# Self-attention start-up reordered: finer-grained key and query hand-offs, a later value bias-add, and earlier MoE weight splitting

A Trainium2 kernel in raw Bass, reviewed for correctness before it was run.

## The reference

~~~python
import numpy as np
import jax
import jax.numpy as jnp
def _softmax(x, axis=-1):
    return jax.nn.softmax(x, axis=axis)
def _gelu(x):
    return jax.nn.gelu(x, approximate=True)
def _silu(x):
    return jax.nn.silu(x)
def _sigmoid(x):
    return jax.nn.sigmoid(x)
def _layernorm(x, axis=-1, eps=1e-05):
    m = jnp.mean(x, axis=axis, keepdims=True)
    v = jnp.var(x, axis=axis, keepdims=True)
    return (x - m) / jnp.sqrt(v + eps)
def _scatter_add(tgt, idx, src, axis=0):
    return tgt.at[idx].add(src)
def _segment_sum(src, seg, n):
    return jax.ops.segment_sum(src, seg, n)
kernel_name = 'mk_perceiver_d1_seqx_r8_101271'
def setup_inputs(seed: int=0):
    np.random.seed(seed)
    _w = jnp.asarray
    def _rec_inputs():
        import jax
        import jax.numpy as jnp
        _rk = jax.random.key(seed)
        x = -0.0003929 + 0.9999 * jax.random.normal(jax.random.fold_in(_rk, 1), (2, 128, 256), jnp.float32)
        _lenS = 128 - jax.random.randint(jax.random.fold_in(_rk, 7), (2,), 0, max(1, 128 // 4) + 1, jnp.int32)
        _lenS2 = 2048 - jax.random.randint(jax.random.fold_in(_rk, 8), (2,), 0, max(1, 2048 // 4) + 1, jnp.int32)
        _ctx_2048P = jax.random.normal(jax.random.fold_in(_rk, 11), (2, 16, 256), jnp.float32)
        _ctx_2048c = jax.random.dirichlet(jax.random.fold_in(_rk, 511), 0.3 * jnp.ones((16,), jnp.float32), (2, 2048))
        _ctx_2048t = jnp.einsum('bsk,bkd->bsd', _ctx_2048c, _ctx_2048P)
        _ctx_2048t = _ctx_2048t * jax.lax.rsqrt(jnp.mean(jnp.square(_ctx_2048t)) + 1e-12) * 0.953939
        ctx_2048 = -0.000514642 + 1.00011 * (_ctx_2048t + 0.3 * jax.random.normal(jax.random.fold_in(_rk, 611), (2, 2048, 256), jnp.float32))
        return (x, ctx_2048)
    x, ctx_2048 = _rec_inputs()
    def _L0_xattn_setup():
        import jax, jax.numpy as jnp
        import numpy as np
        DIM = 256
        NHEADS = 32
        HEAD_DIM = DIM // NHEADS
        EPS = 1e-06
        def _rmsnorm(t):
            return t * jax.lax.rsqrt(jnp.mean(t * t, axis=-1, keepdims=True) + EPS)
        key = jax.random.key(seed)
        kx, kc, kq, kk, kv = jax.random.split(key, 5)
        x = jax.random.normal(kx, (2, 512, DIM), dtype=jnp.float32)
        context = jax.random.normal(kc, (2, 64, DIM), dtype=jnp.float32)
        std = 0.02
        Wq = jax.random.normal(kq, (DIM, DIM), dtype=jnp.float32) * std
        Wk = jax.random.normal(kk, (DIM, DIM), dtype=jnp.float32) * std
        Wv = jax.random.normal(kv, (DIM, DIM), dtype=jnp.float32) * std
        return {'x': x, 'context': context, 'Wq': Wq, 'Wk': Wk, 'Wv': Wv}
    _L0_xattn_all = _L0_xattn_setup()
    _L0_xattn_in = {k: v for k, v in _L0_xattn_all.items() if k in ('Wq', 'Wk', 'Wv')}
    del _L0_xattn_all
    def _L0_attn_setup():
        import jax, jax.numpy as jnp
        import numpy as np
        EMB = 256
        HEADS = 16
        key = jax.random.key(seed)
        k_x, k_wqkv, k_bqkv, k_wo, k_bo = jax.random.split(key, 5)
        B, S, E = (2, 256, EMB)
        x = jax.random.normal(k_x, (B, S, E), dtype=jnp.float32)
        W_qkv = jax.random.normal(k_wqkv, (E, 3 * E), dtype=jnp.float32) * 0.02
        b_qkv = jax.random.normal(k_bqkv, (3 * E,), dtype=jnp.float32) * 0.02
        W_out = jax.random.normal(k_wo, (E, E), dtype=jnp.float32) * 0.02
        b_out = jax.random.normal(k_bo, (E,), dtype=jnp.float32) * 0.02
        return {'x': x, 'W_qkv': W_qkv, 'b_qkv': b_qkv, 'W_out': W_out, 'b_out': b_out}
    _L0_attn_all = _L0_attn_setup()
    _L0_attn_in = {k: v for k, v in _L0_attn_all.items() if k in ('W_qkv', 'b_qkv', 'W_out', 'b_out')}
    del _L0_attn_all
    def _L0_ffn_setup():
        import jax, jax.numpy as jnp
        import numpy as np
        HIDDEN = 256
        FFN = 176
        N_EXPERTS = 64
        TOP_K = 6
        N_SHARED = 2
        SHARED_FFN = FFN * N_SHARED
        ROUTED_SCALING = 1.0
        EPS = 1e-20
        def _moe_forward(x, gate_w, w_gate_up, w_down, ws_gate_up, ws_down):
            T = x.shape[0]
            logits = jnp.einsum('th,eh->te', x.astype(jnp.float32), gate_w.astype(jnp.float32))
            scores = jax.nn.softmax(logits, axis=-1)
            topk_w, topk_ids = jax.lax.top_k(scores, TOP_K)
            topk_w = topk_w / (jnp.sum(topk_w, axis=-1, keepdims=True) + EPS)
            topk_w = topk_w * ROUTED_SCALING
            comb = jnp.zeros((T, N_EXPERTS), dtype=x.dtype)
            comb = comb.at[jnp.arange(T)[:, None], topk_ids].add(topk_w.astype(x.dtype))
            gu = jnp.einsum('th,efh->tef', x, w_gate_up)
            g, u = (gu[..., :FFN], gu[..., FFN:])
            act = jax.nn.silu(g) * u
            act = act * comb[:, :, None]
            routed = jnp.einsum('tef,ehf->th', act, w_down)
            sgu = jnp.einsum('th,fh->tf', x, ws_gate_up)
            sg, su = (sgu[..., :SHARED_FFN], sgu[..., SHARED_FFN:])
            shared = jnp.einsum('tf,hf->th', jax.nn.silu(sg) * su, ws_down)
            return routed + shared
        key = jax.random.key(seed)
        k0, k1, k2, k3, k4, k5 = jax.random.split(key, 6)
        hidden_states = jax.random.normal(k0, (1, 32, HIDDEN), dtype=jnp.float32)
        gate_w = jax.random.normal(k1, (N_EXPERTS, HIDDEN), dtype=jnp.float32) * 0.05
        w_gate_up = jax.random.normal(k2, (N_EXPERTS, 2 * FFN, HIDDEN), dtype=jnp.float32) * 0.02
        w_down = jax.random.normal(k3, (N_EXPERTS, HIDDEN, FFN), dtype=jnp.float32) * 0.02
        ws_gate_up = jax.random.normal(k4, (2 * SHARED_FFN, HIDDEN), dtype=jnp.float32) * 0.02
        ws_down = jax.random.normal(k5, (HIDDEN, SHARED_FFN), dtype=jnp.float32) * 0.02
        return {'hidden_states': hidden_states, 'gate_w': gate_w, 'w_gate_up': w_gate_up, 'w_down': w_down, 'ws_gate_up': ws_gate_up, 'ws_down': ws_down}
    _L0_ffn_all = _L0_ffn_setup()
    _L0_ffn_in = {k: v for k, v in _L0_ffn_all.items() if k in ('gate_w', 'w_gate_up', 'w_down', 'ws_gate_up', 'ws_down')}
    del _L0_ffn_all
    return {'x': x, 'ctx_2048': ctx_2048, 'L0_xattn_Wq': _L0_xattn_in['Wq'], 'L0_xattn_Wk': _L0_xattn_in['Wk'], 'L0_xattn_Wv': _L0_xattn_in['Wv'], 'L0_attn_W_qkv': _L0_attn_in['W_qkv'], 'L0_attn_b_qkv': _L0_attn_in['b_qkv'], 'L0_attn_W_out': _L0_attn_in['W_out'], 'L0_attn_b_out': _L0_attn_in['b_out'], 'L0_ffn_gate_w': _L0_ffn_in['gate_w'], 'L0_ffn_w_gate_up': _L0_ffn_in['w_gate_up'], 'L0_ffn_w_down': _L0_ffn_in['w_down'], 'L0_ffn_ws_gate_up': _L0_ffn_in['ws_gate_up'], 'L0_ffn_ws_down': _L0_ffn_in['ws_down']}
def reference(x, ctx_2048, L0_xattn_Wq, L0_xattn_Wk, L0_xattn_Wv, L0_attn_W_qkv, L0_attn_b_qkv, L0_attn_W_out, L0_attn_b_out, L0_ffn_gate_w, L0_ffn_w_gate_up, L0_ffn_w_down, L0_ffn_ws_gate_up, L0_ffn_ws_down):
    import jax
    import jax.numpy as jnp
    def _L0_xattn_ref(x, context, Wq, Wk, Wv):
        import jax, jax.numpy as jnp
        import numpy as np
        DIM = 256
        NHEADS = 32
        HEAD_DIM = DIM // NHEADS
        EPS = 1e-06
        def _rmsnorm(t):
            return t * jax.lax.rsqrt(jnp.mean(t * t, axis=-1, keepdims=True) + EPS)
        b, n, _ = x.shape
        m = context.shape[1]
        q = x @ Wq.T
        k_raw = context @ Wk.T
        v_raw = context @ Wv.T
        q = q.reshape(b, n, NHEADS, HEAD_DIM).transpose(0, 2, 1, 3)
        kv = jnp.concatenate([k_raw, v_raw], axis=-1)
        kv = kv.reshape(b, m, NHEADS, HEAD_DIM, 2)
        k = kv[..., 0].transpose(0, 2, 1, 3)
        v = kv[..., 1].transpose(0, 2, 1, 3)
        q = _rmsnorm(q)
        k = _rmsnorm(k)
        scale = HEAD_DIM ** (-0.5)
        scores = jnp.einsum('bhnd,bhmd->bhnm', q, k) * scale
        attn = jax.nn.softmax(scores, axis=-1)
        out = jnp.einsum('bhnm,bhmd->bhnd', attn, v)
        return out.transpose(0, 2, 1, 3).reshape(b, n, NHEADS * HEAD_DIM)
    def _L0_attn_ref(x, W_qkv, b_qkv, W_out, b_out):
        import jax, jax.numpy as jnp
        import numpy as np
        EMB = 256
        HEADS = 16
        B, S, E = x.shape
        H = HEADS
        dh = E // H
        qkv = x @ W_qkv + b_qkv
        qkv = qkv.reshape(B, S, H, 3 * dh).transpose(0, 2, 1, 3)
        q, k, v = jnp.split(qkv, 3, axis=-1)
        q = q / jnp.asarray(dh, q.dtype) ** 0.5
        scores = jnp.einsum('bhqd,bhkd->bhqk', q, k)
        weights = jax.nn.softmax(scores, axis=-1)
        attn = jnp.einsum('bhqk,bhkd->bhqd', weights, v)
        attn = attn.transpose(0, 2, 1, 3).reshape(B, S, E)
        return attn @ W_out + b_out
    def _L0_ffn_ref(hidden_states, gate_w, w_gate_up, w_down, ws_gate_up, ws_down):
        import jax, jax.numpy as jnp
        import numpy as np
        HIDDEN = 256
        FFN = 176
        N_EXPERTS = 64
        TOP_K = 6
        N_SHARED = 2
        SHARED_FFN = FFN * N_SHARED
        ROUTED_SCALING = 1.0
        EPS = 1e-20
        def _moe_forward(x, gate_w, w_gate_up, w_down, ws_gate_up, ws_down):
            T = x.shape[0]
            logits = jnp.einsum('th,eh->te', x.astype(jnp.float32), gate_w.astype(jnp.float32))
            scores = jax.nn.softmax(logits, axis=-1)
            topk_w, topk_ids = jax.lax.top_k(scores, TOP_K)
            topk_w = topk_w / (jnp.sum(topk_w, axis=-1, keepdims=True) + EPS)
            topk_w = topk_w * ROUTED_SCALING
            comb = jnp.zeros((T, N_EXPERTS), dtype=x.dtype)
            comb = comb.at[jnp.arange(T)[:, None], topk_ids].add(topk_w.astype(x.dtype))
            gu = jnp.einsum('th,efh->tef', x, w_gate_up)
            g, u = (gu[..., :FFN], gu[..., FFN:])
            act = jax.nn.silu(g) * u
            act = act * comb[:, :, None]
            routed = jnp.einsum('tef,ehf->th', act, w_down)
            sgu = jnp.einsum('th,fh->tf', x, ws_gate_up)
            sg, su = (sgu[..., :SHARED_FFN], sgu[..., SHARED_FFN:])
            shared = jnp.einsum('tf,hf->th', jax.nn.silu(sg) * su, ws_down)
            return routed + shared
        B, S, H = hidden_states.shape
        x = hidden_states.reshape(-1, H)
        out = _moe_forward(x, gate_w, w_gate_up, w_down, ws_gate_up, ws_down)
        return out.reshape(B, S, H)
    x = x + _L0_xattn_ref(_layernorm(x, axis=-1), ctx_2048, L0_xattn_Wq, L0_xattn_Wk, L0_xattn_Wv)
    x = x + _L0_attn_ref(_layernorm(x, axis=-1), L0_attn_W_qkv, L0_attn_b_qkv, L0_attn_W_out, L0_attn_b_out)
    x = x + _L0_ffn_ref(_layernorm(x, axis=-1), L0_ffn_gate_w, L0_ffn_w_gate_up, L0_ffn_w_down, L0_ffn_ws_gate_up, L0_ffn_ws_down)
    return x
_drawn_inputs = setup_inputs
def setup_inputs(seed=0):
    import zlib
    import numpy as np
    out = dict(_drawn_inputs(seed))
    spreads = {}
    factors = {'L0_attn_W_qkv': 2.924,
     'L0_attn_b_qkv': 8.0,
     'L0_attn_W_out': 2.696,
     'L0_attn_b_out': 2.956,
     'L0_ffn_gate_w': 7.936,
     'L0_ffn_w_gate_up': 6.595,
     'L0_ffn_w_down': 6.671,
     'L0_ffn_ws_gate_up': 2.882,
     'L0_ffn_ws_down': 2.871}
    for name, (base, spread) in spreads.items():
        noise = np.random.default_rng([zlib.crc32(name.encode()), seed]).standard_normal(out[name].shape)
        drawn = base * np.exp(spread * noise) if base else spread * noise
        out[name] = jnp.asarray(drawn.astype(out[name].dtype))
    for name, factor in factors.items():
        out[name] = (out[name] * factor).astype(out[name].dtype)
    return out
~~~

## The kernel before

This version passed the check below.

Parts that the change does not touch are left out, as marked.

~~~python
from contextlib import ExitStack
import concourse.bass as bass
from concourse import mybir
P = 128
B = 2
D = 256
KT = D // P
TOK = B * P
CTX = 2048
XH, XD = 32, 8
NG = XH // 4
CHUNKS = B * CTX // P
GRP = 4
GROUPS = CHUNKS // GRP
CPB = CTX // P
PAIRS = CPB // 2
VW = XD + 1
SH, SD = 16, 16
SQ = SH // 4
SVW = SD + 1
E, FFN, TOPK = 64, 176, 6
ROUTED_TILES = E * FFN // P
SHARED_TILES = 3
TILES = ROUTED_TILES + SHARED_TILES
TILE_W = 2 * KT * P + D
RING = 8
SLOTS = 4
LN_EPS, RMS_EPS, TOPK_EPS = 1e-5, 1e-6, 1e-20
QK_UP = 64.0
AV_DOWN = 2.0 ** -6
COMB_UP = 1024.0
W_UP = 64.0
X_UP = 16.0
ACT_UP = 16.0
CTX_UP = 16.0
WKV_UP = 64.0
SEED = 0.68 * 2.0 ** -65
ALU = mybir.AluOpType
ACT = mybir.ActivationFunctionType
AX = mybir.AxisListType.X
# ... lines 41 to 43 left out
UNITS = [(0, 0), (0, 1)]
# ... lines 45 to 66 left out
def perceiver(nc, x, ctxT, wq, wkv, wqk, wsv, bqk, bv, wout, bout, gate, moe, out):
    with ExitStack() as stack:
        def sb(name, shape, dt=F32):
            return stack.enter_context(nc.sbuf_tensor(name, shape, dt))
        def ps(name, shape, dt=F32):
            return stack.enter_context(nc.psum_tensor(name, shape, dt))
        def sem(name):
            return stack.enter_context(nc.semaphore(name))
# ... lines 75 to 113 left out
        HALVES = ((0, 0), (0, 1), (1, 0))
# ... lines 115 to 158 left out
        act_sb = room(2 * TOK).rearrange("p (u t) -> p u t", u=2)
        act_hl = room(SLOTS * TOK).bitcast(F16).rearrange("p (u two t) -> p u two t", u=SLOTS, two=2)
        xT_hl = room(KT * TOK).bitcast(F16).rearrange("p (two k t) -> p two k t", two=2, k=KT)
        w_hl = room(SLOTS * TILE_W).bitcast(F16).rearrange("p (s two n) -> p s two n", s=SLOTS, two=2)
        final = h
        x_in, wq_in, wkv_in, attn_in, y_out = (sem(n) for n in ("x_in", "wq_in", "wkv_in", "attn_in", "y_out"))
# ... lines 165 to 180 left out
        av_ready, av_taken, merged = sem("av_ready"), sem("av_taken"), sem("merged")
        qkv_ready, qT_ready, own_biased, sv_ready = (
            sem(n) for n in ("qkv_ready", "qT_ready", "own_biased", "sv_ready"))
        kbd_ready = [sem("kbd_ready0"), sem("kbd_ready1")]
        s_ready, s_topped, s_exp, p_turned, pT_ready, o_ready, o_out, o_back = (
            sem(n) for n in ("s_ready", "s_topped", "s_exp", "p_turned", "pT_ready", "o_ready", "o_out", "o_back"))
# ... lines 187 to 196 left out
        def _(sp):
# ... lines 198 to 203 left out
            load_ctx(1, 1)
            for dst, src in ((wqk_sb[:, :, :, :], wqk), (wsv_sb[:, :, :], wsv), (bqk_sb[:, :], bqk), (bv_sb[:, :], bv.partition_broadcast(P)),
                             (wout_sb[:, :, :], wout), (bout_sb[:, :], bout.partition_broadcast(P)), (gate_sb[:, :, :], gate)):
                sp.dma_start(dst, src).then_inc(attn_in, 16)
# ... lines 208 to 229 left out
        def _(pool):
# ... lines 231 to 238 left out
            nc.gpsimd.affine_select(out=own_rows[:, :], in_=own_rows[:, :], compare_op=ALU.is_ge, fill=0.0, base=0,
                                    pattern=[[-SD, P // SD]], channel_multiplier=1).then_inc(own_done, 1)
            pool.wait_ge(own_done, 2)
            nc.gpsimd.affine_select(out=own_rows[:, :], in_=own_rows[:, :], compare_op=ALU.is_ge, fill=0.0,
                                    base=SD - 1, pattern=[[SD, P // SD]], channel_multiplier=-1).then_inc(own_done, 1)
            pool.wait_ge(sums_ready, 2)
            nc.gpsimd.memset(q_stage[:, :, :], 0.0).then_inc(q_cleared, 1)
# ... lines 246 to 255 left out
        def _(pe):
# ... lines 257 to 269 left out
            def project(slot, grp, c):
# ... lines 271 to 274 left out
                for kt in range(KT):
                    for n, (ch, wh) in enumerate(HALVES):
                        at = kt * GRP * P + c * P
                        last = nc.tensor.matmul(pj[c % 2][:, :], ctx_hl[:, slot, ch, at:at + P], wkv_hl[:, wh, kt, :],
                                                start=(kt == 0 and n == 0), stop=(kt == KT - 1 and n == 2))
                last.then_inc(kv_ready, 1)
# ... lines 281 to 325 left out
            def scores(slot, cp):
                for half in range(2):
                    c = 2 * cp + half
                    last = nc.tensor.matmul(sc[cp % 2][:, half * 512:(half + 1) * 512],
                                            k_stage[:, slot, c * P:(c + 1) * P], q_stage[:, slot, :],
                                            start=True, stop=True)
                last.then_inc(scores_ready, 1)
            def weigh(slot, cp):
                for two in range(2):
                    for half in range(2):
                        j = 2 * two + half
                        last = nc.tensor.matmul(
                            pj[slot][32 * j:32 * j + 2 * VW, 0:2 * P],
                            v_stage[:, slot, 2 * cp + half, two * 2 * VW:(two + 1) * 2 * VW],
                            probs[:, cp % 4, half * 512 + two * 256:half * 512 + (two + 1) * 256],
                            start=(cp == 0), stop=(cp == PAIRS - 1), tile_position=(0, 32 * j), skip_group_check=True)
                if cp == PAIRS - 1:
# ... lines 343 to 355 left out
            def merge(b):
                for g in range(NG):
                    n = UNITS.index((b, g))
                    pe.wait_ge(av_taken, n + 1)
                    for ab in range(2):
                        for half in range(2):
                            last = nc.tensor.matmul(
                                (turn_bank, av)[b][:, (2 * g + ab) * 2 * VW:(2 * g + ab + 1) * 2 * VW],
                                av_hl[:, n, half, ab * P:(ab + 1) * P],
                                pick[:, ab, :, :].rearrange("p t d -> p (t d)"), start=(half == 0), stop=(half == 1))
                last.then_inc(merged, 1)
            pe.wait_ge(kv_taken, CHUNKS)
# ... lines 368 to 376 left out
            unit(2 * NG - 2, 0)
            merge(0)
            unit(2 * NG - 1, 1, more=False)
            merge(1)
            keep_warm(18)
            turn_h(2, h, h_ready, hT_turned)
            pe.wait_ge(hT_ready, 1)
            pe.wait_ge(attn_in, 7 * 16)
            for qk in (1, 0):
                for half in range(KT):
                    for kt in range(KT):
                        last = nc.tensor.matmul((self_q, self_k)[qk][half], wqk_sb[:, kt, KT * qk + half, :],
                                                hT[:, kt, :], start=(kt == 0), stop=(kt == KT - 1))
                    last.then_inc(qkv_ready, 1)
            for b in range(B):
                last = rows(pj[0], b, wsv_sb, D, at=b * D)
            last.then_inc(qkv_ready, 1)
            def self_bank(u):
                return sc[u // 2 % 2][:, u % 2 * 512:(u % 2 + 1) * 512]
            def self_scores(u):
                b, s = u // SQ, u % SQ
                if u in (0, SQ // 2):
                    pe.wait_ge(kbd_ready[u // 2], 1)
                if u >= 4:
                    pe.wait_ge(o_out, u - 3)
                nc.tensor.matmul(self_bank(u), qT[:, s // 2, b * P:(b + 1) * P],
                                 kbd[:, b, s // 2, s % 2 * 4:s % 2 * 4 + 4, :].rearrange("p j n -> p (j n)"),
                                 start=True, stop=True).then_inc(s_ready, 1)
            def self_turn(u):
                pe.wait_ge(s_exp, u + 1)
                if u >= 2:
                    pe.wait_ge(pT_ready, u - 1)
                for j in range(4):
                    last = nc.tensor.transpose(pj[u % 2][:, j * P:(j + 1) * P], sprob[:, u % 2, j * P:(j + 1) * P],
                                               ident[:, :])
                last.then_inc(p_turned, 1)
            def self_weigh(u):
                b, s = u // SQ, u % SQ
                if u == 0:
                    pe.wait_ge(sv_ready, 1)
                pe.wait_ge(pT_ready, u + 1)
                for j in range(4):
                    last = nc.tensor.matmul(self_bank(u)[32 * j:32 * j + SVW, 0:P], sv[:, b, 4 * s + j, :],
                                            sprobT[:, u % 2, j * P:(j + 1) * P], start=True, stop=True,
                                            tile_position=(0, 32 * j), skip_group_check=True)
                last.then_inc(o_ready, 1)
            def self_back(u):
                b, s = u // SQ, u % SQ
                pe.wait_ge(o_out, u + 1)
                nc.tensor.transpose((turn_bank, av)[b][:, s * P:(s + 1) * P], so[:, u % 2, :],
                                    ident[:, :]).then_inc(o_back, 1)
            units = B * SQ
            pe.wait_ge(qT_ready, 1)
            for u in range(2):
                self_scores(u)
            for u in range(units + 2):
                if u < units:
                    self_turn(u)
                if u >= 2:
                    self_back(u - 2)
                if u + 2 < units:
                    self_scores(u + 2)
                if 1 <= u <= units:
                    self_weigh(u - 1)
                if u >= units:
                    keep_warm(2, pj[0])
            keep_warm(3, pj[0])
            turn_h(1, h, o_norm, oT_turned)
            keep_warm(4, pj[0])
            pe.wait_ge(oT_ready, 1)
            for b in range(B):
                last = rows(pj[1], b, wout_sb, D, at=b * D)
            last.then_inc(y_ready, 1)
            keep_warm(20)
# ... lines 451 to 455 left out
            def up(s, t, routed=True):
                slot = s % SLOTS
                pe.wait_ge(wlo_ready, t + 1)
                bank = sc[slot // 2][:, slot % 2 * 512:(slot % 2 + 1) * 512]
# ... lines 460 to 466 left out
                if routed:
                    if not (isinstance(t, int) and t < 2):
                        pe.wait_ge(weighed, t - 1)
                    last = nc.tensor.matmul((turn_bank, av)[s % 2][:, 0:TOK], onehot[:, bass.ts(t - SHARED_TILES, P)],
                                            combT[:, :], start=True, stop=True)
                last.then_inc(up_ready, 1)
            def down(s, t):
                slot = s % SLOTS
                pe.wait_ge(alo_ready, t + 1)
                for b in range(B):
                    for n, (ah, wh) in enumerate(HALVES):
                        last = nc.tensor.matmul(pj[b][:, 0:D], act_hl[:, slot, ah, b * P:(b + 1) * P],
                                                w_hl[:, slot, wh, 2 * KT * P:TILE_W],
                                                start=(isinstance(t, int) and t == 0 and n == 0),
# ... lines 481 to 483 left out
            pe.wait_ge(xlo_ready, 1)
            for t in range(SHARED_TILES):
                up(t, t, False)
            down(0, 0)
# ... lines 488 to 496 left out
            down(1, 1)
            with pe.Fori(0, TILES // SLOTS - 1) as i:
                for s in range(SLOTS):
                    up(s, SLOTS * i + SLOTS + s)
                    down(s - 2, SLOTS * i + SLOTS + s - 2)
            for t in range(TILES // SLOTS * SLOTS, TILES):
                up(t, t)
                down(t - 2, t - 2)
# ... lines 505 to 507 left out
        def _(act):
            def take_kv(slot, grp, c):
                act.wait_ge(kv_ready, grp * GRP + c + 1)
                if c == 0 and not (isinstance(grp, int) and grp < 2):
                    act.wait_ge(normed, grp - 1)
                src, down = pj[c % 2], 1.0 / (CTX_UP * WKV_UP)
                nc.scalar.activation(ksq[:, slot, c * D:(c + 1) * D], src[:, 0:D], ACT.Square, scale=down)
                nc.scalar.activation(kraw[:, slot, c * D:(c + 1) * D], src[:, 0:D], ACT.Copy, scale=down)
# ... lines 516 to 576 left out
                for cp in range(PAIRS):
                    act.wait_ge(scores_ready, PAIRS * n + cp + 1)
                    nc.scalar.activation(probs[:, cp % 4, :], sc[cp % 2][:, :], ACT.Exp,
                                         scale=XD ** -0.5 / QK_UP ** 2).then_inc(probs_ready, 1)
                    if take_last_keys and 1 <= cp < GRP + 1:
                        take_keys(GROUPS - 1, cp - 1)
            exp_unit(0)
            exp_unit(1, take_last_keys=True)
            with act.Fori(1, NG) as i:
                for slot in range(2):
                    exp_unit(2 * i + slot)
            def split_hi(s, t, loads):
                slot = s % SLOTS
                act.wait_ge(moe_in[s % RING], loads)
                if not (isinstance(t, int) and t < SLOTS):
                    act.wait_ge(down_done, t - SLOTS + 1)
                nc.scalar.activation(w_hl[:, slot, 0, :], ring[:, s % RING, :], ACT.Copy, scale=W_UP).then_inc(whi_ready, 1)
            load_table(1, ACT.Sqrt)
            act.wait_ge(av_taken, 2 * NG)
            ln_roots(GROUPS + 3, B - 1, 1)
            load_table(2, ACT.Exp)
            for t in range(SHARED_TILES):
                split_hi(t, t, 16)
            act.wait_ge(qkv_ready, 2)
            act.wait_ge(own_biased, 1)
            for j in range(P // SD):
                last = nc.scalar.activation(kbd[:, :, 1, j, :], self_k[1].rearrange("p (b n) -> p b n", b=B),
                                            ACT.Identity, scale=own_rows[:, j:j + 1], bias=own_bias[:, j:j + 1])
            last.then_inc(kbd_ready[1], 1)
            units = B * SQ
            def self_exp(u):
                act.wait_ge(s_topped, u + 1)
                if u >= 2:
                    act.wait_ge(p_turned, u - 1)
                for j in range(4):
                    at = u % 2 * 512 + j * P
                    last = nc.scalar.activation(sprob[:, u % 2, j * P:(j + 1) * P], sc[u // 2 % 2][:, at:at + P],
                                                ACT.Exp, bias=less_top[:, 4 * u + j:4 * u + j + 1])
                last.then_inc(s_exp, 1)
            def self_out(u):
                act.wait_ge(o_ready, u + 1)
                if u >= 2:
                    act.wait_ge(o_back, u - 1)
# ... lines 620 to 626 left out
                    self_exp(u + 1)
                    if u + 2 == units:
                        load_table(3, ACT.Sqrt)
            ln_roots(GROUPS + 4, 0, B)
            load_table(4, ACT.Exp)
            act.wait_ge(hT_ready, 2)
            nc.scalar.activation(xT_hl[:, 0, :, :], hT[:, :, :], ACT.Copy, scale=X_UP).then_inc(xhi_ready, 1)
            act.wait_ge(logits_shifted, 1)
            nc.scalar.activation(comb[:, :, :], comb[:, :, :], ACT.Exp).then_inc(gate_exp, 1)
            def silu(s, t):
                act.wait_ge(up_ready, t + 1)
                if not (isinstance(t, int) and t < 2):
                    act.wait_ge(weighed, t - 1)
                slot = s % SLOTS
                nc.scalar.activation(sil[:, s % 2, :], sc[slot // 2][:, slot % 2 * 512:slot % 2 * 512 + TOK],
                                     ACT.Silu, scale=1.0 / (W_UP * X_UP)).then_inc(sil_ready, 1)
            def split_act_hi(s, t):
                act.wait_ge(weighed, t + 1)
                nc.scalar.activation(act_hl[:, s % SLOTS, 0, :], act_sb[:, s % 2, :], ACT.Copy).then_inc(ahi_ready, 1)
            for t in range(RING + 2):
                silu(t, t)
                if t + 2 >= SHARED_TILES:
                    split_hi(t + 2, t + 2, 16 * (1 + (t + 2) // RING))
                split_act_hi(t, t)
            with act.Fori(1, TILES // RING - 1) as i:
                for s in range(2, 2 + RING):
                    silu(s, RING * i + s)
                    split_hi(s + 2, RING * i + s + 2, 16 * i + 16 * (1 + (s + 2) // RING))
                    split_act_hi(s, RING * i + s)
            for t in range((TILES // RING - 1) * RING + 2, TILES):
                silu(t, t)
                if t + 2 < TILES:
                    split_hi(t + 2, t + 2, 16 * (1 + (t + 2) // RING))
                split_act_hi(t, t)
        @block.vector
        def _(dve):
            step = Steps(dve, dve_step)
            v = nc.vector
            def newton_step(n):
                h_, t_, y_ = (a[:, 0:n] for a in (rs_h, rs_t, rs_y))
                for c in range(n):
                    step(v.scalar_tensor_tensor(out=t_[:, c:c + 1], in0=y_[:, c:c + 1], scalar=h_[:, c:c + 1],
                                                in1=y_[:, c:c + 1], op0=ALU.mult, op1=ALU.mult))
                step.wait()
                step.then(v.scalar_tensor_tensor(out=y_, in0=t_, scalar=1.5, in1=y_, op0=ALU.add, op1=ALU.mult))
            def newton_by_column(n):
                x_, h_, t_, y_ = (a[:, 0:n] for a in (rs_x, rs_h, rs_t, rs_y))
                step(v.tensor_scalar(h_, x_, -0.5, None, ALU.mult))
                step.then(v.tensor_scalar(t_.bitcast(U32), x_.bitcast(U32), 1, 0x7FFFFFFF,
                                          ALU.logical_shift_right, ALU.bitwise_xor))
                step.then(v.tensor_scalar(y_, t_, SEED, None, ALU.mult))
                for _ in range(3):
                    newton_step(n)
            def layernorm(batches=range(B), nth_root=None):
# ... lines 681 to 684 left out
                if nth_root is not None:
# ... lines 686 to 688 left out
                    dve.wait_ge(sums_ready, nth_root)
                    step(v.tensor_scalar(rs_h[:, 0:n], mv[:, b0:b0 + n, 1], LN_EPS, -0.5, ALU.add, ALU.mult))
                    dve.wait_ge(roots_ready, nth_root)
                    step.then(v.reciprocal(rs_y[:, 0:n], rs_x[:, 0:n]))
                    newton_step(n)
                else:
                    for b in batches:
                        step(v.bn_aggr(mv[:, b, :], stats[:, b, :]))
                    step.wait()
                    step.then(v.tensor_scalar(rs_x[:, 0:n], mv[:, b0:b0 + n, 1], LN_EPS, None, ALU.add))
                    newton_by_column(n)
                for b in batches:
                    last = v.tensor_scalar(h[:, b, :], xres[:, b, :], mv[:, b, 0:1], rs_y[:, b - b0:b - b0 + 1],
                                           ALU.subtract, ALU.mult)
                if b == B - 1:
                    last.then_inc(h_ready, 1)
# ... lines 705 to 707 left out
            def ask_roots(sq, heads):
                v.tensor_reduce(rs_h[:, 0:heads], sq.rearrange("p (h d) -> p h d", d=XD), AX,
                                ALU.add).then_inc(sums_ready, 1)
            def normalise(nth, raw, hi_lo, heads, lo_at):
                dve.wait_ge(roots_ready, nth)
# ... lines 713 to 716 left out
                for n, hs in enumerate(parts):
                    step(v.scalar_tensor_tensor(out=n3[:, hs, :], in0=raw3[:, hs, :], scalar=QK_UP,
                                                in1=rs_y[:, hs].unsqueeze(2).broadcast_to([P, heads // 2, XD]),
                                                op0=ALU.mult, op1=ALU.mult))
                for hs in parts:
                    step.wait_older(1)
# ... lines 723 to 732 left out
            def split_ctx_hi(slot):
                src = ctx_in_sb[:, slot, :, :].rearrange("p k n -> p (k n)")
                step(v.tensor_scalar(ctx_hl[:, slot, 0, :], src, CTX_UP, None, ALU.mult))
            def split_ctx_lo(slot):
                src = ctx_in_sb[:, slot, :, :].rearrange("p k n -> p (k n)")
                v.scalar_tensor_tensor(out=ctx_hl[:, slot, 1, :], in0=src, scalar=CTX_UP, in1=ctx_hl[:, slot, 0, :],
                                       op0=ALU.mult, op1=ALU.subtract).then_inc(ctx_lo, 1)
            v.memset(ln_eps, LN_EPS).then_inc(eps_set, 1)
            v.memset(rms_eps, RMS_EPS).then_inc(eps_set, 1)
            dve.wait_ge(ident_done, 1)
            step(v.tensor_copy(ident_h[:, :], ident[:, :]))
            idv = ident[:, :].rearrange("p (t half n) -> p t half n", t=2, half=2)
            for ab in range(2):
                step(v.tensor_tensor(pick[:, ab, :, :], idv[:, :, 0, ab * VW:(ab + 1) * VW],
                                     idv[:, :, 1, ab * VW:(ab + 1) * VW], ALU.add))
            dve.wait_ge(x_in, 16)
            layernorm(nth_root=1)
            dve.wait_ge(wkv_hi, 1)
            v.scalar_tensor_tensor(out=wkv_hl[:, 1, :, :].rearrange("p k n -> p (k n)"),
                                   in0=wkv_sb[:, :, :].rearrange("p k n -> p (k n)"), scalar=WKV_UP,
                                   in1=wkv_hl[:, 0, :, :].rearrange("p k n -> p (k n)"),
                                   op0=ALU.mult, op1=ALU.subtract).then_inc(wkv_lo, 1)
            dve.wait_ge(ctx_hi, 1)
            split_ctx_lo(0)
# ... lines 757 to 763 left out
            step.wait()
            q_halves = q32.rearrange("p h (half two d) -> p h half two d", half=2, two=2)
            v.tensor_copy(q_halves[:, :, :, 1, :], q_halves[:, :, :, 0, :]).then_inc(q_normed, 1)
            may_split(0, 2, 32)
# ... lines 768 to 792 left out
            for grp in range(GROUPS):
# ... lines 794 to 805 left out
                if grp == GROUPS - 1:
                    for b in range(B):
                        last = v.memset(pj[b][:, :], 0.0)
                    last.then_inc(sums_cleared, 1)
                normalise_keys(grp % 2, grp)
            stage(1, *UNITS[1])
            def take_av(n, slot):
                dve.wait_ge(av_ready, n + 1)
                src, to = pj[slot][:, 0:2 * P], av_hl[:, bass.ds(n, 1), :, :]
                hi, lo = (to[:, :, half, :].rearrange("p u n -> p (u n)") for half in range(2))
                step.then(v.tensor_scalar(hi, src, AV_DOWN, None, ALU.mult))
                v.scalar_tensor_tensor(out=lo, in0=src, scalar=AV_DOWN, in1=hi, op0=ALU.mult,
                                       op1=ALU.subtract).then_inc(av_taken, 1)
            dve.wait_ge(attn_in, 7 * 16)
            dve.wait_ge(own_done, 3)
            v.tensor_scalar(own_bias[:, :], own_rows[:, :], bqk_sb[:, KT + 1:KT + 2], None,
                            ALU.mult).then_inc(own_biased, 1)
            dve.wait_ge(turn_free, CHUNKS)
            with dve.Fori(0, NG - 2) as i:
# ... lines 825 to 834 left out
            for b in range(B):
# ... lines 836 to 840 left out
                step.then(v.reciprocal(rec, got[:, :, :, :, XD]))
                new = h[:, b, :].rearrange("p (g t ab d) -> p g t ab d", g=NG, t=2, ab=2)
                for ab in range(2):
                    step(v.tensor_tensor(new[:, :, :, ab, :], got[:, :, :, ab, 0:XD],
                                         rec[:, :, :, ab].unsqueeze(3).broadcast_to([P, NG, 2, XD]), ALU.mult))
                step.wait()
                step.then(v.tensor_tensor(xres[:, b, :], xres[:, b, :], h[:, b, :], ALU.add))
                layernorm(range(b, b + 1), nth_root=GROUPS + 3 if b == B - 1 else None)
            take_hT(2, hT_turned, hT_ready)
            def split_lo(s, t):
                slot = s % SLOTS
                dve.wait_ge(whi_ready, t + 1)
                v.scalar_tensor_tensor(out=w_hl[:, slot, 1, :], in0=ring[:, s % RING, :], scalar=W_UP,
                                       in1=w_hl[:, slot, 0, :], op0=ALU.mult, op1=ALU.subtract).then_inc(wlo_ready, 1)
            step(v.tensor_tensor(xres[:, :, :], xres[:, :, :], bout_sb[:, :].unsqueeze(1).broadcast_to([P, B, D]),
                                 ALU.add))
            v.memset(sv[:, :, :, SD:SVW], 1.0)
            dve.wait_ge(qkv_ready, 1)
            for j in range(P // SD):
                last = v.tensor_scalar(kbd[:, :, 0, j, :], self_k[0].rearrange("p (b n) -> p b n", b=B),
                                       bqk_sb[:, KT:KT + 1], own_rows[:, j:j + 1], ALU.add, ALU.mult)
            last.then_inc(kbd_ready[0], 1)
            dve.wait_ge(qkv_ready, 4)
            for half in range(KT):
                last = v.tensor_scalar(qT[:, half, :], self_q[half], bqk_sb[:, half:half + 1], SD ** -0.5,
                                       ALU.add, ALU.mult)
            last.then_inc(qT_ready, 1)
            dve.wait_ge(qkv_ready, 5)
            v.tensor_tensor(sv[:, :, :, 0:SD], pj[0][:, :].rearrange("p (b h d) -> p b h d", b=B, h=SH),
                            bv_sb[:, :].rearrange("p (h d) -> p h d", h=SH).unsqueeze(1).broadcast_to([P, B, SH, SD]),
                            ALU.add).then_inc(sv_ready, 1)
            def self_tops(u):
                dve.wait_ge(s_ready, u + 1)
                src = sc[u // 2 % 2][:, u % 2 * 512:(u % 2 + 1) * 512].rearrange("p (h n) -> p h n", h=4)
                v.tensor_reduce(less_top[:, 4 * u:4 * u + 4], src, AX, ALU.max, negate=True).then_inc(s_topped, 1)
            def self_take_turned(u):
                dve.wait_ge(p_turned, u + 1)
                if u >= 2:
                    dve.wait_ge(o_ready, u - 1)
                v.tensor_copy(sprobT[:, u % 2, :], pj[u % 2][:, :]).then_inc(pT_ready, 1)
            def self_norm(b):
                dve.wait_ge(o_back, SQ * (b + 1))
                got = (turn_bank, av)[b][:, :].rearrange("p (h d) -> p h d", d=32)
                step.then(v.reciprocal(srec[:, b, 0:SH], got[:, :, SD]))
                return v.tensor_tensor(h[:, b, :].rearrange("p (h d) -> p h d", d=SD), got[:, :, 0:SD],
                                       srec[:, b, 0:SH].unsqueeze(2).broadcast_to([P, SH, SD]), ALU.mult)
            units = B * SQ
            self_tops(0)
            for u in range(units):
                if u + 1 < units:
                    self_tops(u + 1)
                self_take_turned(u)
                if u == SQ + 2:
                    step(self_norm(0))
            self_norm(1).then_inc(o_norm, 1)
            take_hT(1, oT_turned, oT_ready)
            for t in range(SHARED_TILES):
                split_lo(t, t)
            dve.wait_ge(y_ready, 1)
            xflat = xres[:, :, :].rearrange("p b n -> p (b n)")
            step.then(v.tensor_tensor(xflat, xflat, pj[1][:, :], ALU.add))
            def gate_up(s, t, routed=True):
                slot = s % SLOTS
                upv = sc[slot // 2][:, slot % 2 * 512 + TOK:(slot % 2 + 1) * 512]
                dve.wait_ge(sil_ready, t + 1)
                share = COMB_UP if routed else 1.0
                to = gated if routed else act_sb
                first = v.scalar_tensor_tensor(out=to[:, s % 2, :], in0=upv, scalar=ACT_UP / (W_UP * X_UP * share),
                                               in1=sil[:, s % 2, :], op0=ALU.mult, op1=ALU.mult)
                if routed:
                    step.then(first)
                    v.tensor_tensor(act_sb[:, s % 2, :], gated[:, s % 2, :], (turn_bank, av)[s % 2][:, 0:TOK],
                                    ALU.mult).then_inc(weighed, 1)
                else:
                    first.then_inc(weighed, 1)
            def split_act_lo(s, t):
                slot = s % SLOTS
                dve.wait_ge(ahi_ready, t + 1)
                v.tensor_tensor(act_hl[:, slot, 1, :], act_sb[:, s % 2, :], act_hl[:, slot, 0, :],
# ... lines 920 to 927 left out
            v.scalar_tensor_tensor(out=xT_hl[:, 1, :, :].rearrange("p k t -> p (k t)"),
                                   in0=hT[:, :, :].rearrange("p k t -> p (k t)"), scalar=X_UP,
                                   in1=xT_hl[:, 0, :, :].rearrange("p k t -> p (k t)"),
                                   op0=ALU.mult, op1=ALU.subtract).then_inc(xlo_ready, 1)
            def over_experts(a):
                return a.unsqueeze(2).broadcast_to([P, B, E])
            dve.wait_ge(logits_ready, 1)
            lg = turn_bank[:, 0:B * E].rearrange("p (b e) -> p b e", b=B)
# ... lines 936 to 939 left out
            dve.wait_ge(gate_exp, 1)
            step.then(v.tensor_reduce(total, comb[:, :, :], AX, ALU.add))
            step.then(v.reciprocal(total, total))
            step.then(v.tensor_tensor(p_in, comb[:, :, :], over_experts(total), ALU.mult))
            for b in range(B):
                step(v.max(top8[:, b, :], ppad[:, b, :]))
            step.wait()
            step.then(v.tensor_copy(topk[:, :, 0:TOPK], top8[:, :, 0:TOPK]))
            step(v.tensor_reduce(part, topk[:, :, 0:TOPK], AX, ALU.add))
            for b in range(B):
                step(v.match_replace(out=prep[:, b, :], in_to_replace=topk[:, b, :], in_values=ppad[:, b, :],
                                     imm_value=-3.0))
            gate_up(0, 0, False)
            step.wait()
            step(v.tensor_scalar(part, part, TOPK_EPS, 1.0 / COMB_UP, ALU.add, ALU.mult))
            step.then(v.tensor_tensor(prep[:, :, 0:E], p_in, prep[:, :, 0:E], ALU.not_equal))
            step(v.reciprocal(part, part))
            split_act_lo(0, 0)
            step.then(v.tensor_tensor(prep[:, :, 0:E], p_in, prep[:, :, 0:E], ALU.mult))
            step.then(v.tensor_tensor(comb[:, :, :], prep[:, :, 0:E], over_experts(part), ALU.mult))
            step.then(v.tensor_copy(comb_hl[:, :, 0, :], comb[:, :, :]))
            v.tensor_tensor(comb_hl[:, :, 1, :], comb[:, :, :], comb_hl[:, :, 0, :],
                            ALU.subtract).then_inc(comb_ready, 1)
            dve.wait_ge(comb_turned, 1)
            v.tensor_copy(combT[:, :], av[:, :].bitcast(F16)[:, 0:TOK]).then_inc(combT_ready, 1)
            for t in range(1, RING + 2):
                gate_up(t, t, t >= SHARED_TILES)
                if t + 2 >= SHARED_TILES:
                    split_lo(t + 2, t + 2)
                split_act_lo(t, t)
            with dve.Fori(1, TILES // RING - 1) as i:
                step.enter(i, 1, RING)
                for s in range(2, 2 + RING):
                    gate_up(s, RING * i + s)
                    split_lo(s + 2, RING * i + s + 2)
                    split_act_lo(s, RING * i + s)
            step.leave(TILES // RING - 2)
            for t in range((TILES // RING - 1) * RING + 2, TILES):
                gate_up(t, t)
                if t + 2 < TILES:
                    split_lo(t + 2, t + 2)
                split_act_lo(t, t)
            dve.wait_ge(down_done, TILES)
            for b in range(B):
                last = v.scalar_tensor_tensor(out=final[:, b, :], in0=pj[b][:, 0:D], scalar=1.0 / (W_UP * ACT_UP),
                                              in1=xres[:, b, :], op0=ALU.mult, op1=ALU.add)
            last.then_inc(final_ready, 1)
def kernel(**inputs):
    import numpy as np
# ... lines 989 to 997 left out
    arrays["wkv"] = kparts(np.concatenate([w[:, 0].T, w[:, 1].T], axis=1))
    wqkv = a["L0_attn_W_qkv"].reshape(D, SH, 3, SD)
    bqkv = a["L0_attn_b_qkv"].reshape(SH, 3, SD)
    arrays["wqk"] = kparts(wqkv[:, :, :2].transpose(0, 2, 1, 3).reshape(D, -1)).reshape(P, KT, 2 * KT, P)
    arrays["bqk"] = np.ascontiguousarray(bqkv[:, :2].transpose(1, 0, 2).reshape(2 * KT, P).T)
# ... lines 1003 to 1010 left out
    for n, (routed, shared) in enumerate(((gu[:, :FFN], sgu[:2 * FFN]), (gu[:, FFN:], sgu[2 * FFN:]))):
        rows = np.zeros((TILES * P, D), gu.dtype)
        rows[:2 * FFN] = shared
        rows[SHARED_TILES * P:] = routed.reshape(-1, D)
        moe[:, :, n * KT * P:(n + 1) * KT * P] = rows.reshape(TILES, P, KT, P).transpose(0, 3, 2, 1).reshape(
            TILES, P, KT * P)
    rows = np.zeros((TILES * P, D), gu.dtype)
    rows[:2 * FFN] = sdn.T
    rows[SHARED_TILES * P:] = dn.transpose(0, 2, 1).reshape(-1, D)
    moe[:, :, 2 * KT * P:] = rows.reshape(TILES, P, D)
    arrays["moe"] = moe
    nc = bacc.Bacc("TRN2", target_bir_lowering=False, num_devices=1)
    order = ["x", "ctxT", "wq", "wkv", "wqk", "wsv", "bqk", "bv", "wout", "bout", "gate", "moe"]
    args = [nc.dram_tensor(f"{n}_dram", arrays[n].shape, F32, kind="ExternalInput").ap() for n in order]
    out = nc.dram_tensor("out_dram", (P, B, D), F32, kind="ExternalOutput").ap()
# ... lines 1026 to 1029 left out
~~~

## The change

The change lets the self-attention scores start sooner. The block-diagonal keys of half 0 are published in two parts and the biased queries one half at a time, so the first score matmul need not wait for all of them. The value bias-add moves off the path to `self_tops(0)` and into the unit loop, next to the first point that needs it. A fourth MoE weight tile is split ahead of time, and three of the low-half splits move into the wait before the last normalisation, to shorten the start of the MoE phase.

~~~diff
--- before.py
+++ after.py
@@ -394,10 +394,11 @@
             def self_bank(u):
                 return sc[u // 2 % 2][:, u % 2 * 512:(u % 2 + 1) * 512]
             def self_scores(u):
                 b, s = u // SQ, u % SQ
-                if u in (0, SQ // 2):
-                    pe.wait_ge(kbd_ready[u // 2], 1)
+                if u < 3:
+                    pe.wait_ge(kbd_ready[u // 2], u % 2 + 1)
+                    pe.wait_ge(qT_ready, min(u + 1, KT))
                 if u >= 4:
                     pe.wait_ge(o_out, u - 3)
                 nc.tensor.matmul(self_bank(u), qT[:, s // 2, b * P:(b + 1) * P],
                                  kbd[:, b, s // 2, s % 2 * 4:s % 2 * 4 + 4, :].rearrange("p j n -> p (j n)"),
@@ -425,9 +426,8 @@
                 pe.wait_ge(o_out, u + 1)
                 nc.tensor.transpose((turn_bank, av)[b][:, s * P:(s + 1) * P], so[:, u % 2, :],
                                     ident[:, :]).then_inc(o_back, 1)
             units = B * SQ
-            pe.wait_ge(qT_ready, 1)
             for u in range(2):
                 self_scores(u)
             for u in range(units + 2):
                 if u < units:
@@ -594,9 +594,9 @@
             load_table(1, ACT.Sqrt)
             act.wait_ge(av_taken, 2 * NG)
             ln_roots(GROUPS + 3, B - 1, 1)
             load_table(2, ACT.Exp)
-            for t in range(SHARED_TILES):
+            for t in range(SLOTS):
                 split_hi(t, t, 16)
             act.wait_ge(qkv_ready, 2)
             act.wait_ge(own_biased, 1)
             for j in range(P // SD):
@@ -644,9 +644,9 @@
                 act.wait_ge(weighed, t + 1)
                 nc.scalar.activation(act_hl[:, s % SLOTS, 0, :], act_sb[:, s % 2, :], ACT.Copy).then_inc(ahi_ready, 1)
             for t in range(RING + 2):
                 silu(t, t)
-                if t + 2 >= SHARED_TILES:
+                if t + 2 >= SLOTS:
                     split_hi(t + 2, t + 2, 16 * (1 + (t + 2) // RING))
                 split_act_hi(t, t)
             with act.Fori(1, TILES // RING - 1) as i:
                 for s in range(2, 2 + RING):
@@ -858,18 +858,15 @@
             dve.wait_ge(qkv_ready, 1)
             for j in range(P // SD):
                 last = v.tensor_scalar(kbd[:, :, 0, j, :], self_k[0].rearrange("p (b n) -> p b n", b=B),
                                        bqk_sb[:, KT:KT + 1], own_rows[:, j:j + 1], ALU.add, ALU.mult)
-            last.then_inc(kbd_ready[0], 1)
-            dve.wait_ge(qkv_ready, 4)
-            for half in range(KT):
-                last = v.tensor_scalar(qT[:, half, :], self_q[half], bqk_sb[:, half:half + 1], SD ** -0.5,
-                                       ALU.add, ALU.mult)
-            last.then_inc(qT_ready, 1)
-            dve.wait_ge(qkv_ready, 5)
-            v.tensor_tensor(sv[:, :, :, 0:SD], pj[0][:, :].rearrange("p (b h d) -> p b h d", b=B, h=SH),
-                            bv_sb[:, :].rearrange("p (h d) -> p h d", h=SH).unsqueeze(1).broadcast_to([P, B, SH, SD]),
-                            ALU.add).then_inc(sv_ready, 1)
+                if j in (3, 7):
+                    last.then_inc(kbd_ready[0], 1)
+                if j == 5:
+                    dve.wait_ge(qkv_ready, 4)
+                    for half in range(KT):
+                        v.tensor_scalar(qT[:, half, :], self_q[half], bqk_sb[:, half:half + 1], SD ** -0.5,
+                                        ALU.add, ALU.mult).then_inc(qT_ready, 1)
             def self_tops(u):
                 dve.wait_ge(s_ready, u + 1)
                 src = sc[u // 2 % 2][:, u % 2 * 512:(u % 2 + 1) * 512].rearrange("p (h n) -> p h n", h=4)
                 v.tensor_reduce(less_top[:, 4 * u:4 * u + 4], src, AX, ALU.max, negate=True).then_inc(s_topped, 1)
@@ -888,15 +885,21 @@
             self_tops(0)
             for u in range(units):
                 if u + 1 < units:
                     self_tops(u + 1)
+                if u == 0:
+                    dve.wait_ge(qkv_ready, 5)
+                    v.tensor_tensor(sv[:, :, :, 0:SD], pj[0][:, :].rearrange("p (b h d) -> p b h d", b=B, h=SH),
+                                    bv_sb[:, :].rearrange("p (h d) -> p h d", h=SH).unsqueeze(1).broadcast_to([P, B, SH, SD]),
+                                    ALU.add).then_inc(sv_ready, 1)
                 self_take_turned(u)
                 if u == SQ + 2:
                     step(self_norm(0))
+            for t in range(SLOTS - 1):
+                split_lo(t, t)
             self_norm(1).then_inc(o_norm, 1)
             take_hT(1, oT_turned, oT_ready)
-            for t in range(SHARED_TILES):
-                split_lo(t, t)
+            split_lo(SLOTS - 1, SLOTS - 1)
             dve.wait_ge(y_ready, 1)
             xflat = xres[:, :, :].rearrange("p b n -> p (b n)")
             step.then(v.tensor_tensor(xflat, xflat, pj[1][:, :], ALU.add))
             def gate_up(s, t, routed=True):
@@ -963,9 +966,9 @@
             dve.wait_ge(comb_turned, 1)
             v.tensor_copy(combT[:, :], av[:, :].bitcast(F16)[:, 0:TOK]).then_inc(combT_ready, 1)
             for t in range(1, RING + 2):
                 gate_up(t, t, t >= SHARED_TILES)
-                if t + 2 >= SHARED_TILES:
+                if t + 2 >= SLOTS:
                     split_lo(t + 2, t + 2)
                 split_act_lo(t, t)
             with dve.Fori(1, TILES // RING - 1) as i:
                 step.enter(i, 1, RING)
~~~

## The check

The check is the build for the chip, then a run in the instruction-level simulator with its race detector on. The run must end, and the outputs must be finite and agree with the reference within bounds. The ways it can end:

A. it passes
B. a data race: two accesses to the same memory (SBUF, PSUM or DRAM) that nothing orders, a PSUM bank conflict among them
C. a semaphore race: a wait that different increments can meet, or an increment or clear that is not ordered with a wait and can change what the wait sees
D. deadlock or hang: instructions wait on each other for ever, whether the build finds the cycle, the simulator stops, or the run times out
E. NaN or inf turns up in an output or on the way
F. wrong values: finite, but they differ from the reference by more than the check allows
G. a read of memory that was never written or still holds another tile's data, or an access out of bounds
H. the build refuses the kernel: no space, an operand or instruction that the hardware rules do not allow, or a check of the builder such as low-precision accumulation
I. the chip stops the program with an error

## The review, before the run

**Highest risk: `pj[0]` between the value projection and the first transpose.**

PE writes V into `pj[0]` with `rows(pj[0], b, wsv_sb, D, at=b * D)` and raises `qkv_ready` to 5. DVE reads all of `pj[0][:, :]` in the `sv` tensor_tensor. PE then overwrites the same 512 columns in `self_turn(0)`, which transposes into `pj[u % 2][:, j * P:(j + 1) * P]`.

`self_turn(0)` waits only on `pe.wait_ge(s_exp, u + 1)`; its `pT_ready` wait starts at u = 2. `s_exp` = 1 comes from ACT's `self_exp(0)`, which waits for `s_topped` >= 1, which DVE raises in `self_tops(0)`.

- Before: the `sv` read stood ahead of `self_tops(0)` in DVE order. The chain sv read, `s_topped`, `s_exp`, `self_turn(0)` therefore protected the bank without naming it.
- After: DVE order is `self_tops(0)`, `self_tops(1)`, `wait_ge(qkv_ready, 5)`, `sv`, `self_take_turned(0)`. The read now follows the increment that releases the overwrite.

No other edge closes this. PE's `sv_ready` wait is in `self_weigh(0)`, issued at u = 1, after `self_turn(0)` and `self_turn(1)`. The new `kbd_ready` and `qT_ready` waits also concern DVE work earlier than `sv`. In the visible code, `sv_ready` is waited on nowhere else.

The overlap is real in time too. After `self_tops(0)`, DVE needs roughly 0.66 µs for the 512-column `self_tops(1)` and about as long for `sv`. ACT needs about 1 µs for four 128-column Exp activations. PE can then write `pj[0]` while DVE is still reading it. The Trainium skill's PSUM page calls two engines on one bank and quadrant at once a collision, so this is a bank conflict as well as a write-after-read race.

**Second: the banks of `self_k` and `self_q`.**

`self_scores(0)` now starts after key blocks j = 0..3 and query half 0. DVE may still be reading `self_k[0]` for j = 6..7 and `self_q[1]`. Their definitions are not shown. If either lies in the first bank of `sc[0]`, this is another unordered overwrite.

**Counts checked.**

- `kbd_ready[0]` gets two increments, at j = 3 and j = 7. Units 0 and 1 wait for 1 and 2, matching `s % 2 * 4` blocks 0..3 and 4..7.
- `kbd_ready[1]` gets one increment, and unit 2 waits for 1.
- `qT_ready` gets two increments. Units 0, 1 and 2 wait for 1, 2 and 2. Units 0 and 1 use half 0, and unit 2 uses half 1. Safe.
- `qkv_ready` rises 1..5 on PE without waiting for DVE's new order, so `wait_ge(qkv_ready, 4)` inside the j loop cannot block for ever.
- The `sv` wait for 5 is met by PE before any score matmul. `self_weigh(0)` then gets `sv_ready` before DVE needs `o_ready`. No cycle.
- `split_hi` covers 0..3, then 4..11 (t = 2..9). `split_lo` covers 0..2, 3, then 4..11. Each tile is split once and in order, so `whi_ready` and `wlo_ready` still count tiles.
- Tile 3 uses slot 3, its first use, so no `down_done` wait is needed. `moe_in[3]` needs 16, its first load.
- `split_lo(0..2)` before `self_norm(1)` needs `whi_ready` <= 3. ACT raises that before its key work, so there is no deadlock.
- Slot 3 of `w_hl` is written earlier than before. Slots 0..2 of the same tensor were already written at that point; the aliasing in `room` is hidden, so a small doubt remains.

**Values.** Formulas, scales and dtypes are unchanged. The ones column of `sv` is still set before use. If the transposes won the race, `sv` would hold probabilities instead of values, but the race detector should report first.

Least trusted place: the moved `sv` read of `pj[0]` against `self_turn(0)`.

Chances: A 5%, B 88%, C 1%, D 2%, E 0.5%, F 2%, G 1%, H 0.3%, I 0.2%.

Forecast: B

## The result

The version failed with a data race.

~~~text
PsumBankConflict: PSUM bank conflict (core 0): PE WRITE(proj0) and the earlier DVE READ(proj0) both use PSUM bank 4, partitions 0-31, and nothing orders them: the earlier instruction is DVE instruction #296 and engine PE is only synchronized with DVE instructions through #294. Two engines may not access one 2048-byte PSUM bank within the same 32-partition quadrant at the same time, reads included and whether or not their bytes overlap (here partitions 0-127 on DVE and 0-127 on PE): the bank is one single-ported RAM per partition and the hardware does not arbitrate. On trn2 the NEFF runs to completion and NRT reports TRAINIUM_NC_ERROR_TYPE_PSUM_COLLISION (NRT_EXEC_COMPLETED_WITH_ERR, code 1004), a colliding read can return corrupted data and a colliding Activation or DVE write is mostly dropped; measured for every pairing of a PE write, an Activation read or write and a DVE read or write in one block, clean across quadrants and across banks. Order the two with a semaphore wait, or put them on different banks. (neuron-cc's scheduler fences such pairs, in a pass concourse does not run; Tile serializes the accesses to each PSUM bank.)
Prior Instruction I-2974 : DVE TensorTensor wait:S[qkv_ready]>=5 out=[dt.float32@kT_set+4608:[[16384, 128], [17, 32], [1, 16]]] in=[dt.float32@proj0_set:[[512, 128], [1, 512]], dt.float32@bv_sb_set:[[256, 128], [0, 2], [1, 256]]] op=AluOpType.add  update:S[sv_ready]++1
Current Instruction I-1226 :  PE Matmult wait:S[s_exp]>=1 out=[dt.float32@proj0_set:[[512, 128], [1, 128]]] in=[dt.float32@ident_set:[[128, 128], [1, 128]], dt.float32@kT_set+5408:[[16384, 128], [1, 128]]] start_tensor_calc=True stop_tensor_calc=True is_transpose=True tile_size=(128, 128) tile_position=(0, 0) 
~~~

## The repair

A later version passed the same check. Against the failing version:

~~~diff
--- before.py
+++ after.py
@@ -383,44 +383,44 @@
             pe.wait_ge(hT_ready, 1)
             pe.wait_ge(attn_in, 7 * 16)
             for qk in (1, 0):
                 for half in range(KT):
                     for kt in range(KT):
                         last = nc.tensor.matmul((self_q, self_k)[qk][half], wqk_sb[:, kt, KT * qk + half, :],
                                                 hT[:, kt, :], start=(kt == 0), stop=(kt == KT - 1))
                     last.then_inc(qkv_ready, 1)
             for b in range(B):
-                last = rows(pj[0], b, wsv_sb, D, at=b * D)
+                last = rows(pj[1], b, wsv_sb, D, at=b * D)
             last.then_inc(qkv_ready, 1)
             def self_bank(u):
                 return sc[u // 2 % 2][:, u % 2 * 512:(u % 2 + 1) * 512]
             def self_scores(u):
                 b, s = u // SQ, u % SQ
                 if u < 3:
                     pe.wait_ge(kbd_ready[u // 2], u % 2 + 1)
                     pe.wait_ge(qT_ready, min(u + 1, KT))
                 if u >= 4:
                     pe.wait_ge(o_out, u - 3)
                 nc.tensor.matmul(self_bank(u), qT[:, s // 2, b * P:(b + 1) * P],
                                  kbd[:, b, s // 2, s % 2 * 4:s % 2 * 4 + 4, :].rearrange("p j n -> p (j n)"),
                                  start=True, stop=True).then_inc(s_ready, 1)
             def self_turn(u):
+                if u == 1:
+                    pe.wait_ge(sv_ready, 1)
                 pe.wait_ge(s_exp, u + 1)
                 if u >= 2:
                     pe.wait_ge(pT_ready, u - 1)
                 for j in range(4):
                     last = nc.tensor.transpose(pj[u % 2][:, j * P:(j + 1) * P], sprob[:, u % 2, j * P:(j + 1) * P],
                                                ident[:, :])
                 last.then_inc(p_turned, 1)
             def self_weigh(u):
                 b, s = u // SQ, u % SQ
-                if u == 0:
-                    pe.wait_ge(sv_ready, 1)
                 pe.wait_ge(pT_ready, u + 1)
                 for j in range(4):
                     last = nc.tensor.matmul(self_bank(u)[32 * j:32 * j + SVW, 0:P], sv[:, b, 4 * s + j, :],
                                             sprobT[:, u % 2, j * P:(j + 1) * P], start=True, stop=True,
                                             tile_position=(0, 32 * j), skip_group_check=True)
                 last.then_inc(o_ready, 1)
             def self_back(u):
                 b, s = u // SQ, u % SQ
                 pe.wait_ge(o_out, u + 1)
@@ -882,19 +882,19 @@
                 return v.tensor_tensor(h[:, b, :].rearrange("p (h d) -> p h d", d=SD), got[:, :, 0:SD],
                                        srec[:, b, 0:SH].unsqueeze(2).broadcast_to([P, SH, SD]), ALU.mult)
             units = B * SQ
             self_tops(0)
             for u in range(units):
                 if u + 1 < units:
                     self_tops(u + 1)
                 if u == 0:
                     dve.wait_ge(qkv_ready, 5)
-                    v.tensor_tensor(sv[:, :, :, 0:SD], pj[0][:, :].rearrange("p (b h d) -> p b h d", b=B, h=SH),
+                    v.tensor_tensor(sv[:, :, :, 0:SD], pj[1][:, :].rearrange("p (b h d) -> p b h d", b=B, h=SH),
                                     bv_sb[:, :].rearrange("p (h d) -> p h d", h=SH).unsqueeze(1).broadcast_to([P, B, SH, SD]),
                                     ALU.add).then_inc(sv_ready, 1)
                 self_take_turned(u)
                 if u == SQ + 2:
                     step(self_norm(0))
             for t in range(SLOTS - 1):
                 split_lo(t, t)
             self_norm(1).then_inc(o_norm, 1)
             take_hT(1, oT_turned, oT_ready)
~~~

## Which parts matter

Each of these was run through the same check:

- the repair without its part at lines 416 to 417 (from `if u == 0:`) of the failing version: passed the check
- the repair without its part at lines 392 to 392 (from `last = rows(pj[0], b, wsv_sb, D, at=b * D)`) of the failing version: gave wrong values ("output 0 (2, 128, 256): relative error 1.428e+01 (under 2e-2 is asked for); farthest at (0, 126, 164): 426.19085693359375 for -3.6686205863952637")
- only the part of the repair at lines 392 to 392 (from `last = rows(pj[0], b, wsv_sb, D, at=b * D)`) of the failing version: failed with a data race, as before
- only the part of the repair at lines 407 to 407 (from `pe.wait_ge(s_exp, u + 1)`) of the failing version: failed with a data race, as before
- only the part of the repair at lines 416 to 417 (from `if u == 0:`) of the failing version: failed with a data race, as before
- only the part of the repair at lines 891 to 891 (from `v.tensor_tensor(sv[:, :, :, 0:SD], pj[0][:, :].rearrange("p (b h d) ->`) of the failing version: failed with a data race, as before

## Why

**The fault.** The change moves the `sv` bias-add, which reads all of `pj[0]`, behind the increment that lets PE overwrite that bank. No new wait replaces the order that is lost.

PE writes V with `last = rows(pj[0], b, wsv_sb, D, at=b * D)`. DVE reads `pj[0][:, :]` in the tensor_tensor that raises `sv_ready`. PE then writes the bank again in `self_turn(0)`, which transposes into `pj[u % 2]`. At u = 0 that function waits only on `pe.wait_ge(s_exp, u + 1)`.

**Before the change**, `sv` preceded `self_tops(0)` in DVE order. The chain from `self_tops(0)` through `s_topped`, `self_exp(0)` and `s_exp` to `self_turn(0)` carried the `sv` read with it.

**After the change**, DVE order is `self_tops(0)`, `self_tops(1)`, `sv`. The first `s_topped` increment now fires two DVE instructions before the read. The only wait on `sv_ready` in the printed code is in `self_weigh(0)`, which PE issues at loop trip u = 1, after `self_turn(0)` and `self_turn(1)`.

**The message fits this.** The PE instruction waits for `S[s_exp]>=1`, so it belongs to u = 0. It writes 128 columns from offset 0 of `proj0_set`, which is j = 0. The DVE instruction waits for `S[qkv_ready]>=5` and updates `S[sv_ready]`, so it is `sv`, given as #296. PE is synchronised through #294. One instruction, `self_tops(1)`, stands between `self_tops(0)` and `sv`, so #294 fits `self_tops(0)`.

**The repair.** Three parts work together.

- Line 392 and line 891 move V, its write and its read, to `pj[1]`. `self_turn(0)` then touches a bank that DVE is not reading.
- The wait inserted at line 407, `if u == 1: pe.wait_ge(sv_ready, 1)`, holds `self_turn(1)`, the first transpose into `pj[1]`, until `sv` has finished.

This is a cure. Every reuse of the bank that holds V now follows the read, and `self_turn(0)` need not wait for it.

**What the runs decide.**

- Line 392 alone, line 407 alone and the removal at 416 to 417 alone each leave `sv` reading `pj[0]`, and each still fails with a data race. The wait alone guards u = 1, while the reported write is at u = 0.
- Line 891 alone still races. `sv` then reads `pj[1]`, and `self_turn(1)` is released by `self_tops(1)`, still one instruction before `sv`. Its message is not printed, so that site is read from the code.
- The repair without line 392 gives wrong values and no race report. V stays in `pj[0]` while `sv` reads `pj[1]`. Beside the run of line 891 alone, this shows that the wait supplies the order, since removing a wait at 416 to 417 can add none.
- The repair with the old wait left in `self_weigh` passed, so deleting it is tidying. `self_turn(1)` precedes `self_weigh(0)` in PE order and already covers its use of `sv`.

The finer `kbd_ready` and `qT_ready` hand-offs and the earlier MoE splits remain in the passing version and have nothing to do with the failure.

**Not settled.** A smaller repair would keep V in `pj[0]` and wait for `sv_ready` in `self_turn` at u = 0 (not run). It closes no cycle in the visible order, because `sv` and the DVE work ahead of it wait on PE for V and the first two scores, which PE issues earlier, but it holds the first transpose back until `sv` is done. Lines 392 and 891 without the wait were also not run; by the code, `self_turn(1)` would then race on `pj[1]`.

## On a chip

It would do harm whenever the two overlap: the Trainium skill's PSUM page says that two engines on one bank and quadrant raise a collision error and that colliding reads mostly return wrong data. By the code, a transpose that lands ahead of the read would also put probabilities where `sv` expects values. No run above shows whether the accesses overlap in time on a chip.

## The review in hindsight

The review named the fault exactly and chose the right letter. The deciding step was to write out DVE order before and after the move and to ask which increment releases the overwrite: "The read now follows the increment that releases the overwrite." It then closed the other way out by placing the `sv_ready` wait in `self_weigh(0)`, after both transposes.

One passage is weaker than it sounds. "The overlap is real in time too" rests on rounded estimates of about 1.3 µs of DVE work against about 1 µs on ACT, before semaphore and PE latency. That margin is too thin to assert overlap, and the argument did not need it, because the tool objects that "nothing orders them".

The second suspicion, the banks of `self_k` and `self_q`, was fairly marked as resting on definitions left out. The passing repair leaves that code unchanged, so the check found no race there. The count checks on `kbd_ready`, `qT_ready` and the weight splits agree with the same passing run.

## What to carry to other kernels

When a read is moved later in one engine's stream, list every increment it now comes after, and check whether any of them releases a writer of the bank being read. An order that held only because of program position vanishes with the move and has to be restored at or before the first overwrite; a wait at the first use of the result does not cover an overwrite issued ahead of it. Moving the data to another bank moves the hazard to that bank's next writer, so the order against that writer has to be checked again, and the producer and the reader have to change bank together.
